# A change to a kernel

A Trainium2 kernel in raw Bass. Each change is traced through the code before it is run; then its result is given, and at the end why.

## The inputs

The reference program's inputs, by name, type and shape:

~~~text
x: float32 [4, 512, 512]
ctx_2048: float32 [4, 1024, 512]
mask_BxS2_bf1: bool [4, 1024]
L0_attn_wq_comp: float32 [512, 128]
L0_attn_wq_up: float32 [128, 2048]
L0_attn_wk: float32 [512, 128]
L0_attn_wv: float32 [512, 128]
L0_attn_q_norm_w: float32 [128]
L0_attn_k_norm_w: float32 [128]
L0_attn_sink_logit: float32 [16]
L0_attn_out_w1: float32 [4, 512, 512]
L0_attn_out_w2: float32 [2048, 512]
L0_xattn_Wq: float32 [512, 512]
L0_xattn_Wk: float32 [512, 128]
L0_xattn_Wv: float32 [512, 128]
L0_xattn_Wo: float32 [512, 512]
L0_ffn_w_gate: float32 [2048, 512]
L0_ffn_w_up: float32 [2048, 512]
L0_ffn_w_down: float32 [512, 2048]
~~~

## The kernel

This version passes the check below. Parts that the changes do not touch are left out, as marked.

~~~python
import concourse.bass as bass
from concourse import mybir
from contextlib import ExitStack
F32 = mybir.dt.float32
F32R = mybir.dt.float32r
BF16 = mybir.dt.bfloat16
U8 = mybir.dt.uint8
ALU = mybir.AluOpType
ACT = mybir.ActivationFunctionType
AXX = mybir.AxisListType.X
P = 128
B, T, D = 4, 512, 512
DC = D // P
TILES = B * T // P
TPB = T // P
H1 = 16
G1 = 4
GROUPS = H1 // G1
STEPS = TILES * GROUPS
SPB = TPB * GROUPS
ROT = 64
EPS_RMS = 1e-6
EPS_LN = 1e-5
QSCALE = 32 ** -0.5
F = 2048
FFN_CHUNKS = 24
MAGIC = 1.5 * 2.0 ** 23
EPS_Q = 1e-5
BIG = 1e30
def clear_semaphores(nc, sems):
    nums = sorted(s.num for s in sems)
    first = 0
    for k in range(1, len(nums) + 1):
        if k == len(nums) or nums[k] != nums[k - 1] + 1:
            nc.gpsimd.sem_clear(range(nums[first], nums[k - 1] + 1))
            first = k
class CrossFetch:
    def __init__(self, nc, stack, shared, ctx_t, wq, wk, wv):
        def sem(name):
            return stack.enter_context(nc.semaphore("x_" + name))
# ... lines 41 to 50 left out
    def early(self, sp):
        ctx_t, wq, wk, wv = self.sources
        sp.dma_start(self.wk, wk.rearrange("(c p) n -> p c n", p=P)).then_inc(self.wk_in, 16)
        for j in range(2):
            sp.dma_start(self.ctxT[:, j], ctx_t[0, :, j * 512:(j + 1) * 512].rearrange("(c p) n -> p c n", p=P)).then_inc(self.ctx_in[j], 16)
        sp.dma_start(self.wq, wq.rearrange("(c p) n -> p c n", p=P)).then_inc(self.wq_in, 16)
        sp.dma_start(self.wv, wv.rearrange("(c p) n -> p c n", p=P)).then_inc(self.wv_in, 16)
    def late(self, sp, x1_rows):
        for i in range(TPB):
            sp.dma_start(self.xt[:, i, :], x1_rows[i * P:(i + 1) * P, :]).then_inc(self.x1_in[i], 16)
def decoder_layer(nc, ins, out):
    x1 = nc.dram_tensor("x1_scratch", [B * T, D], F32, kind="Internal").ap()
    x2 = nc.dram_tensor("x2_scratch", [B * T, D], F32, kind="Internal").ap()
    ffn_quant = nc.dram_tensor("ffn_quant", [3, P, 8192], BF16, kind="Internal").ap()
    ffn_total = nc.dram_tensor("ffn_total", [3, P], F32, kind="Internal").ap()
    with ExitStack() as stack:
        shared = stack.enter_context(nc.sbuf_tensor("shared", [P, 9216], F32))
        ident = stack.enter_context(nc.sbuf_tensor("ident", [P, P], F32))
        ident_bf = stack.enter_context(nc.sbuf_tensor("ident_bf", [P, P], BF16))
        rows = stack.enter_context(nc.sbuf_tensor("rows", [P, 3, D], F32))
        x1_stored = [stack.enter_context(nc.semaphore(f"x1_stored{j}")) for j in range(2)]
        x2_stored = [stack.enter_context(nc.semaphore(f"x2_stored{j}")) for j in range(3)]
        w_mean = stack.enter_context(nc.sbuf_tensor("w_mean", [P, 3], F32))
        fetch = CrossFetch(nc, stack, shared, ins["ctx_2048"], ins["L0_xattn_Wq"], ins["L0_xattn_Wk"], ins["L0_xattn_Wv"])
        ffn_x = [shared[:, 8192 + j * D:8192 + (j + 1) * D] for j in range(2)]
        ffn_x_in = [stack.enter_context(nc.semaphore(f"ffn_x_in{j}")) for j in range(2)]
        ffn_in = [stack.enter_context(nc.semaphore(f"ffn_in{m}")) for m in range(3)]
# ... lines 78 to 87 left out
def phase_self_attention(nc, x_rows, x1_rows, wq_comp, wq_up, wk, wv, q_norm_w, k_norm_w, sink,
                         w1t, w2, c_rope, c_window, c_ident, shared, w_mean, ident, ident_bf, rows, x1_stored, ffn_w, ffn_quant, ffn_total, fetch):
    with ExitStack() as stack:
        def sb(name, shape, dt=F32):
            return stack.enter_context(nc.sbuf_tensor("a_" + name, shape, dt))
        def ps(name, shape=(P, 512)):
            return stack.enter_context(nc.psum_tensor("a_" + name, list(shape), F32))
        sems = []
        def sem(name):
            sems.append(stack.enter_context(nc.semaphore("a_" + name)))
            return sems[-1]
# ... lines 99 to 160 left out
        row_sum = sb("row_sum", [P, 2, G1])
        den = sb("den", [P, 2, G1])
        inv_den = sb("inv_den", [P, 2, G1])
        pT_hi = sb("pT_hi", [P, 2, G1 * P], F32R)
# ... lines 165 to 193 left out
        scores_made, s_max_ready, neg_max_ready = sem("scores_made"), sem("s_max_ready"), sem("neg_max_ready")
        sink_arg_ready, sink_exp_ready, exp_ready, den_ready, inv_ready, p_ready = (
            sem(n) for n in ("sink_arg_ready", "sink_exp_ready", "exp_ready", "den_ready", "inv_ready", "p_ready"))
        pT_made, pT_hi_ready, pT_lo_ready = sem("pT_made"), sem("pT_hi_ready"), sem("pT_lo_ready")
        a_made, aT_hi_ready, aT_lo_ready = sem("a_made"), sem("aT_hi_ready"), sem("aT_lo_ready")
# ... lines 199 to 206 left out
        CS = range(-9, STEPS + 3)
        def blocks(t):
            n4 = t % TPB
            return [n4 - 1, n4] if n4 else [n4]
        def tile_of(c, ahead):
            return (c + ahead) // 4 if (c + ahead) % 4 == 0 and 0 <= (c + ahead) // 4 < TILES else None
        def merged_heads(c):
            return range(4) if c == -8 else range(2 * (c + 9), 2 * (c + 9) + 2) if -8 < c < -1 else []
        def merge_bank(m):
            return (ps_s[:, 0:2, :], ps_s[:, 2:4, :], ps_pT[:, 0:1, :], ps_pT[:, 1:2, :])[m % 4].rearrange("p a n -> p (a n)")
# ... lines 217 to 221 left out
        def ffn_source(k):
            w, m = ffn_w[k // 8], k % 8
            if k // 8 < 2:
                return w[m // 2 * P:(m // 2 + 1) * P, m % 2 * 1024:(m % 2 + 1) * 1024]
            return w[2 * m * P:(2 * m + 2) * P, :].rearrange("(c p) n -> p c n", p=P)
        def chunk_view(buf, k):
            return buf.rearrange("p (c n) -> p c n", c=2) if k // 8 == 2 else buf
        def raw_part(m):
            at = rows[:, m - 5, :] if m >= 5 else work[:, m * 512:(m + 1) * 512]
            return at.rearrange("p (c n) -> p c n", c=DC)
# ... lines 232 to 235 left out
            def load_x(t):
                sp.dma_start(xt[:, t % XR1, :], x_rows[t * P:(t + 1) * P, :]).then_inc(x_in[t % XR1], 16)
            def load_merge(g):
                if g >= 2:
                    sp.wait_ge(w12_made, 4 * (g - 1))
                sp.dma_start(w1_raw[:, g % 2], w1t[g].rearrange("(c p) i -> p c i", p=P)).then_inc(w12_in[g % 2], 16)
                sp.dma_start(w2_raw[:, g % 2], w2[g * D:(g + 1) * D, :].rearrange("(c p) n -> p c n", p=P))\
                    .then_inc(w12_in[g % 2], 16)
# ... lines 244 to 258 left out
            def load_abs(k):
                if k == 0:
                    sp.wait_ge(w12_made, H1)
                if k >= 4:
                    sp.wait_ge(f_part_ready, k - 3)
                sp.dma_start(chunk_view(f_abs[:, k % 4, :], k), ffn_source(k)).then_inc(f_abs_in[k % 4], 16)
            def load_raw(k):
                if k >= 2:
                    sp.wait_ge(f_clip_ready, k - 1)
                sp.dma_start(chunk_view(f_raw[:, k % 2, :], k), ffn_source(k)).then_inc(f_raw_in[k % 2], 16)
            def store_quant(k):
                sp.wait_ge(f_quant_ready, k + 1)
                sp.dma_start(ffn_quant[k // 8, :, k % 8 * 1024:(k % 8 + 1) * 1024], f_quant[:, k % 2, :]).then_inc(f_stored[k % 2], 16)
            def store_sums(t):
                sp.wait_ge(f_sum_ready, t + 1)
                sp.dma_start(ffn_total[t:t + 1, :].rearrange("a p -> p a"), f_sum[:, t:t + 1]).then_inc(f_sum_out, 16)
            def load_sums(t):
                sp.wait_ge(f_sum_out, 16 * (t + 1))
                sp.dma_start(f_all[:, t, :], ffn_total[t:t + 1, :].broadcast_to([P, P])).then_inc(f_all_in, 16)
# ... lines 278 to 318 left out
            def split_part(m):
                act.wait_ge(part_in[m], 16)
                act.activation(parts[m][1], raw_part(m), ACT.Copy).then_inc(part_hi_ready, 1)
# ... lines 322 to 408 left out
        def _(dve):
# ... lines 410 to 415 left out
            def split_part(m):
                dve.wait_ge(part_hi_ready, m + 1)
                dve.tensor_tensor(out=parts[m][2], in0=raw_part(m), in1=parts[m][1].bitcast(F32), op=ALU.subtract)\
                    .then_inc(part_lo_ready, 1)
            for c in CS:
# ... lines 421 to 512 left out
                if 0 <= c < STEPS:
                    dve.wait_ge(den_ready, c + 1)
                    dve.reciprocal(inv_den[:, c % 2, :], den[:, c % 2, :]).then_inc(inv_ready, 1)
                if 0 <= c - 1 < STEPS:
                    k = c - 1
# ... lines 518 to 522 left out
        def _(pool):
            pool.wait_ge(const_ready, 4)
            pool.wait_ge(const_in, 96)
            def rotate(x, tmp, n4, heads, mul_ready, count, rope_ready):
                cos = rope[:, n4, 0:2, :].rearrange("p a c -> p (a c)").unsqueeze(1).to_broadcast([P, heads, ROT])
                nsin = rope[:, n4, 2:3, :].to_broadcast([P, heads, 32])
                psin = rope[:, n4, 3:4, :].to_broadcast([P, heads, 32])
                pool.tensor_tensor(out=tmp[:, :, 0, :], in0=x[:, :, 0:ROT], in1=cos, op=ALU.mult).then_inc(mul_ready, 1)
                pool.tensor_tensor(out=tmp[:, :, 1, 0:32], in0=x[:, :, 32:64], in1=nsin, op=ALU.mult).then_inc(mul_ready, 1)
                pool.tensor_tensor(out=tmp[:, :, 1, 32:64], in0=x[:, :, 0:32], in1=psin, op=ALU.mult).then_inc(mul_ready, 1)
                pool.wait_ge(mul_ready, count)
                pool.tensor_tensor(out=x[:, :, 0:ROT], in0=tmp[:, :, 0, :], in1=tmp[:, :, 1, :], op=ALU.add).then_inc(rope_ready, 1)
            for c in CS:
# ... lines 536 to 555 left out
                if 0 <= c < STEPS:
# ... lines 557 to 561 left out
                    pool.wait_ge(exp_ready, 4 * c + 4)
                    pool.tensor_tensor(out=den[:, c % 2, :], in0=row_sum[:, c % 2, :], in1=sink_exp[:, c % 2, :], op=ALU.add)\
                        .then_inc(den_ready, 1)
                    pool.wait_ge(inv_ready, c + 1)
                    pool.tensor_tensor(out=p[:, c % 2, :, 0:w], in0=p[:, c % 2, :, 0:w],
                                       in1=inv_den[:, c % 2, :].unsqueeze(2).to_broadcast([P, G1, w]), op=ALU.mult).then_inc(p_ready, 1)
# ... lines 568 to 573 left out
            def three(out_ap, hi, lo, rhs_hi, rhs_lo, start, stop):
                pe.matmul(out_ap, hi, rhs_hi, start=start, stop=False)
                pe.matmul(out_ap, hi, rhs_lo, start=False, stop=False)
                return pe.matmul(out_ap, lo, rhs_hi, start=False, stop=stop)
# ... lines 578 to 592 left out
            def queries_read(c):
                if 0 <= c + 1 < STEPS:
                    pe.wait_ge(qT_lo_ready, c + 2)
# ... lines 596 to 711 left out
HX, HPG, DH = 16, 4, 32
GX = HX // HPG
S = 1024
KB = S // P
MASKED = 2.0 ** 127
HEADS = B * HX
ROWS = 3 * DH
def phase_cross_attention(nc, x1_rows, x2_rows, ctx_t, mask, wo, c_slopes, c_slope_cols, c_key_rows, shared, ident, rows, x1_stored,
                          x2_stored, fetch, ffn_quant, ffn_in, ffn_x, ffn_x_in):
    with ExitStack() as stack:
        def sb(name, shape, dt=F32):
            return stack.enter_context(nc.sbuf_tensor("x_" + name, shape, dt))
        def ps(name, shape):
            return stack.enter_context(nc.psum_tensor("x_" + name, list(shape), F32))
        sems = []
        def sem(name):
            sems.append(stack.enter_context(nc.semaphore("x_" + name)))
            return sems[-1]
        half_neg = sb("half_neg", [P, TPB])
        slopes = sb("slopes", [P, HX])
        slope_cols = sb("slope_cols", [P, HX, 4])
        wq_sb, wk_sb, wv_sb, ctxT, xt = fetch.wq, fetch.wk, fetch.wv, fetch.ctxT, fetch.xt
        hT = sb("hT", [P, DC, T])
        wo_sb = sb("wo", [P, DC, D])
        mask_u8 = sb("mask_u8", [P, S], U8)
        mask_row = sb("mask_row", [P, 512])
        any_valid = sb("any_valid", [P, 2])
        stats = sb("stats", [P, TPB, 6])
        mv = sb("mv", [P, TPB, 2])
        ln_var = sb("ln_var", [P, TPB])
        ln_rstd = sb("ln_rstd", [P, TPB])
        ln_bias = sb("ln_bias", [P, TPB])
        q_hi = sb("q_hi", [P, T], F32R)
        q_lo = sb("q_lo", [P, T], F32R)
        k_hi = sb("k_hi", [P, S], F32R)
        k_lo = sb("k_lo", [P, S], F32R)
        Q = sb("Q", [P, HX, T], F32R)
        K = sb("K", [P, GX, S], F32R)
        V = sb("V", [P, 2, KB, GX, 3 * DH], F32R)
        maxes = sb("maxes", [P, 2, P])
        p = sb("p", [P, 3, 2, T])
        p_hi = sb("p_hi", [P, 4, 2, T], F32R)
        p_lo = sb("p_lo", [P, 3, 2, T], F32R)
        key_rows = p[:, 0:1, :, :].rearrange("p a j n -> p (a j n)")
        pv_lo = sb("pv_lo", [P, T])
        num = sb("num", [P, 2, T])
        den = sb("den", [P, 2, T])
        aT = sb("aT", [P, GX + 1, T])
        x1t = rows
        ps_a = ps("ps_a", (P, 2, 512))
        ps_b = ps("ps_b", (P, 2, 512))
        ps_o = [ps(f"ps_o{k}", (P, 512)) for k in range(2)]
        ps_j = ps("ps_j", (P, 512))
        ps_x = ps("ps_x", (P, 512))
        rows_in, cols_in = sem("rows_in"), sem("cols_in")
        wk_in, wv_in, wq_in, ctx_in, x1_in = fetch.wk_in, fetch.wv_in, fetch.wq_in, fetch.ctx_in, fetch.x1_in
        wo_in, mask_in = sem("wo_in"), sem("mask_in")
        res_in = [sem(f"res_in{j}") for j in range(3)]
        last_in, last_stored = sem("last_in"), sem("last_stored")
        q_spread = [sem(f"q_spread{g}") for g in range(GX)]
        k_spread = [sem(f"k_spread{g}") for g in range(GX)]
        ones_ready, half_ready, q_rows_ready, k_rows_ready, mask_ready, valid_ready = (
            sem(n) for n in ("ones_ready", "half_ready", "q_rows_ready", "k_rows_ready", "mask_ready", "valid_ready"))
        stats_ready, mv_ready, var_ready, rstd_ready, bias_ready, h_ready = (
            sem(n) for n in ("stats_ready", "mv_ready", "var_ready", "rstd_ready", "bias_ready", "h_ready"))
        first_k_made, first_k_hi_ready, first_k_lo_ready, first_norm_made, first_hT_ready, first_q_made, first_q_hi_ready, first_q_ready = (
            sem(n) for n in ("first_k_made", "first_k_hi_ready", "first_k_lo_ready", "first_norm_made", "first_hT_ready", "first_q_made",
                             "first_q_hi_ready", "first_q_ready"))
        first_heads_hi_ready, first_heads_dup_ready, first_heads_lo_ready = (
            sem(n) for n in ("first_heads_hi_ready", "first_heads_dup_ready", "first_heads_lo_ready"))
        job_made, job_hi_ready, job_read = sem("job_made"), sem("job_hi_ready"), sem("job_read")
        norm_made, norm_read = sem("norm_made"), sem("norm_read")
        a_ready, slope_ready, max_ready, max_made, max_row_ready = (
            sem(n) for n in ("a_ready", "slope_ready", "max_ready", "max_made", "max_row_ready"))
        b_ready, exp_ready, hi_ready, lo_ready, pv_done = (
            sem(n) for n in ("b_ready", "exp_ready", "hi_ready", "lo_ready", "pv_done"))
        o_copied, num_ready, inv_ready, aT_ready = (
            sem(n) for n in ("o_copied", "num_ready", "inv_ready", "aT_ready"))
        UNITS = [(c, r) for c in range(-2, HEADS + 1) for r in range(4)]
        ORDER = (("Q", 2, 0), ("Q", 3, 0), ("K", 0, 1), ("K", 1, 1), ("V", 0, 1), ("out", 0, -1), ("out", 1, -1), ("out", 2, -1),
                 ("out", 3, -1), ("Q", 0, 1), ("V", 1, 1), ("Q", 1, 1))
        pieces, finished, finished_at = {}, [], {}
        def add_job(u, job):
            for k in range(4):
                pieces[divmod(u + k, 4)] = job, k
            finished.append(job)
            finished_at[divmod(u + 3, 4)] = job
        add_job(-4, ("V", 0, 0))
        add_job(0, ("V", 1, 0))
        for b in range(B):
            for n, (name, i, later) in enumerate(ORDER):
                if 0 <= b + later < B:
                    add_job(4 * HX * b + 5 * (n + 1 if b == 0 and n < 5 else n), (name, i, b + later))
        def norm_of(c, r):
            b, hh = divmod(c, HX)
            i = hh - (2 if b else 3)
            return (i, b + 1) if r == 3 and 0 <= c < HEADS and 0 <= i < TPB and b + 1 < B else None
        def jobs_until(name, part, batch):
            return finished.index((name, part, batch)) + 1
        def unit_before(c, r):
            return (c, r - 1) if r else (c - 1, 3)
        def q_stage(g, b):
            return (p_hi[:, g, 0, :], p_lo[:, g, 0, :]) if b == 0 and g < 2 else (q_hi[:, :], q_lo[:, :])
        def scores_bank(n):
            return ps_b if n < 8 and n % 2 else ps_a
        def queries_spread(g, b):
            return 192 * (b + 1) - (96 if g == 0 else 0)
        def last_rows(i):
            return hT[:, 0, :] if i == 0 else x1t[:, (TPB * (B - 1) + i) % 3, :]
        stack.callback(clear_semaphores, nc, sems + fetch.sems + x1_stored)
        block = stack.enter_context(nc.Block())
        @block.sync
        def _(sp):
            def load_x1(b, i):
                sp.dma_start(xt[:, i, :], x1_rows[b * T + i * P:b * T + (i + 1) * P, :]).then_inc(x1_in[i], 16)
            def load_ctx(b, j):
                sp.dma_start(ctxT[:, j], ctx_t[b, :, j * 512:(j + 1) * 512].rearrange("(c p) n -> p c n", p=P))\
                    .then_inc(ctx_in[j], 16)
            def load_mask(b):
                sp.dma_start(mask_u8[:, :], mask[b:b + 1, :].broadcast_to([P, S])).then_inc(mask_in, 16)
            def load_residual(b, i):
                k = TPB * b + i
                if k >= 3:
                    sp.wait_ge(x2_stored[k % 3], 16 * (k // 3))
                sp.dma_start(x1t[:, k % 3, :], x1_rows[k * P:(k + 1) * P, :]).then_inc(res_in[k % 3], 16)
            def store_x2(b, i):
                k = TPB * b + i
                sp.wait_ge(job_read, jobs_until("out", i, b))
                sp.dma_start(x2_rows[k * P:(k + 1) * P, :], x1t[:, k % 3, :]).then_inc(x2_stored[k % 3], 16)
            def spread_keys(b, g):
                if b:
                    sp.wait_ge(job_read, jobs_until("K", 1, b))
                    sp.wait_ge(b_ready, 4 * (HX * (b - 1) + HPG * (g + 1)))
                else:
                    sp.wait_ge(first_k_lo_ready, 2)
                    sp.wait_ge(k_rows_ready, 2 if g else 1)
                sp.wait_ge(mask_ready, 2 * (b + 1))
                rows = slice(g * DH, (g + 1) * DH)
                sp.dma_start(K[0:DH, g, :].bitcast(F32), k_hi[rows, :].bitcast(F32)).then_inc(k_spread[g], 16)
                sp.dma_start(K[DH:2 * DH, g, :].bitcast(F32), k_lo[rows, :].bitcast(F32)).then_inc(k_spread[g], 16)
                sp.dma_start(K[2 * DH:3 * DH, g, :].bitcast(F32), k_hi[rows, :].bitcast(F32)).then_inc(k_spread[g], 16)
                for j in range(2):
                    sp.dma_start(K[ROWS + 2:ROWS + 3, g, j * 512:(j + 1) * 512].bitcast(F32), mask_row[32 * j:32 * j + 1, :])\
                        .then_inc(k_spread[g], 16)
            def spread_queries(b, g):
                if b or g >= 2:
# ... lines 858 to 860 left out
                if b:
                    sp.wait_ge(b_ready, 4 * (HX * (b - 1) + HPG * (g + 1)))
                hi, lo = q_stage(g, b)
                for j in range(2 if b == g == 0 else 0, HPG):
                    rows = slice(j * DH, (j + 1) * DH)
                    sp.dma_start(Q[0:DH, HPG * g + j, :].bitcast(F32), hi[rows, :].bitcast(F32)).then_inc(q_spread[g], 16)
                    sp.dma_start(Q[DH:2 * DH, HPG * g + j, :].bitcast(F32), hi[rows, :].bitcast(F32)).then_inc(q_spread[g], 16)
                    sp.dma_start(Q[2 * DH:3 * DH, HPG * g + j, :].bitcast(F32), lo[rows, :].bitcast(F32)).then_inc(q_spread[g], 16)
            load_mask(0)
            spread_keys(0, 0)
# ... lines 871 to 936 left out
        def _(act):
# ... lines 938 to 940 left out
            def normed(b, i):
                act.wait_ge(bias_ready, TPB * b + i + 1)
                act.activation(xt[:, i, :], xt[:, i, :], ACT.Identity, scale=ln_rstd[:, i:i + 1], bias=ln_bias[:, i:i + 1])\
                    .then_inc(h_ready, 1)
            def evacuate(name, i, b):
# ... lines 946 to 948 left out
                        for g in range(GX):
                            act.wait_ge(k_spread[g], 80 * b)
                    act.activation(k_hi[:, i * 512:(i + 1) * 512], ps_j[:, :], ACT.Copy).then_inc(job_hi_ready, 1)
                if name == "Q":
                    if b and i == 0:
                        act.wait_ge(q_spread[3], queries_spread(3, b - 1))
                    elif b or i == 3:
                        act.wait_ge(q_spread[i - 1], queries_spread(i - 1, b))
                    act.activation(q_hi[:, :], ps_j[:, :], ACT.Copy, scale=QSCALE).then_inc(job_hi_ready, 1)
                if name == "V":
                    if b >= 2:
                        act.wait_ge(pv_done, 4 * HX * (b - 1))
                    act.activation(V[:, b % 2, 4 * i:4 * i + 4, :, 0:DH], ps_j[:, :].rearrange("p (t g d) -> p t g d", g=GX, d=DH),
                                   ACT.Copy).then_inc(job_hi_ready, 1)
            def first_k(i):
                act.wait_ge(first_k_made, i + 1)
                act.activation(k_hi[:, i * 512:(i + 1) * 512], ps_b[:, i, :], ACT.Copy).then_inc(first_k_hi_ready, 1)
            def key_rows_of(groups):
                act.activation(K[ROWS:ROWS + 4, groups, :], key_rows[ROWS:ROWS + 4, :].unsqueeze(1).broadcast_to(
                    [4, groups.stop - groups.start, S]), ACT.Copy).then_inc(k_rows_ready, 1)
            first_k(0)
            act.wait_ge(rows_in, 32)
            key_rows_of(slice(0, 1))
            for i in range(TPB):
                normed(0, i)
            first_k(1)
            for i in range(TPB):
                act.wait_ge(first_norm_made, i + 1)
                bank = (ps_a[:, 0, :], ps_a[:, 1, :], ps_o[0][:, :], ps_o[1][:, :])[i]
                act.activation(hT[:, :, i * P:(i + 1) * P], bank.rearrange("p (c n) -> p c n", c=DC), ACT.Copy)\
                    .then_inc(first_hT_ready, 1)
            def first_q_hi(i):
                act.wait_ge(first_q_made, i + 1)
                act.activation(q_stage(i, 0)[0], (ps_j[:, :], ps_x[:, :])[i], ACT.Copy, scale=QSCALE).then_inc(first_q_hi_ready, 1)
            act.wait_ge(first_q_made, 1)
            for j in range(2):
                act.activation(Q[0:DH, j, :], ps_j[j * DH:(j + 1) * DH, :], ACT.Copy, scale=QSCALE).then_inc(first_heads_hi_ready, 1)
            for j in range(2):
                act.wait_ge(first_heads_hi_ready, j + 1)
                act.activation(Q[DH:2 * DH, j, :], Q[0:DH, j, :].bitcast(F32), ACT.Copy).then_inc(first_heads_dup_ready, 1)
            act.wait_ge(first_heads_lo_ready, 2)
            first_q_hi(0)
            key_rows_of(slice(1, GX))
            act.wait_ge(k_rows_ready, 2)
            for c, r in UNITS:
                v, b = 4 * c + r, c // HX
                work = 0 <= c < HEADS
                if work:
                    act.wait_ge(b_ready, v + 1)
                    if r == 0 and c % HX == 0:
                        act.wait_ge(valid_ready, b + 1)
                    if v >= 3:
                        act.wait_ge(lo_ready, v - 2)
                    act.activation(p[:, v % 3, :, :], ps_b[:, :, :], ACT.Exp, scale=any_valid[:, b % 2:b % 2 + 1]).then_inc(exp_ready, 1)
                done = finished_at.get(unit_before(c, r))
                if done and done[0] != "out":
                    evacuate(*done)
                if (c, r) == (-1, 0):
                    first_q_hi(1)
                if norm_of(*unit_before(c, r)):
                    i, later = norm_of(*unit_before(c, r))
                    act.wait_ge(norm_made, TPB * (later - 1) + i + 1)
                    act.activation(hT[:, :, i * P:(i + 1) * P], ps_x[:, :].rearrange("p (c n) -> p c n", c=DC), ACT.Copy)\
                        .then_inc(norm_read, 1)
                if r == 1 and norm_of(c, 3):
                    normed(norm_of(c, 3)[1], norm_of(c, 3)[0])
                if r == 3 and c >= 1:
                    k = c - 1
                    j, G = k % HPG, k // HPG
                    act.wait_ge(pv_done, 4 * c)
                    if k >= 1:
                        act.wait_ge(num_ready, k)
                    act.activation(pv_lo[0:DH, :], ps_o[k % 2][DH:2 * DH, :], ACT.Copy).then_inc(o_copied, 1)
                    if j == 0 and G >= 2:
                        act.wait_ge(aT_ready, G - 1)
                    act.activation(den[j * DH:(j + 1) * DH, G % 2, :], ps_o[k % 2][2 * DH:3 * DH, :], ACT.Copy).then_inc(o_copied, 1)
                if work:
                    act.wait_ge(exp_ready, v + 1)
                    if c:
                        act.wait_ge(pv_done, v - 3)
                    elif r < 2:
                        act.wait_ge(q_spread[r], queries_spread(r, 0))
                    act.activation(p_hi[:, r], p[:, v % 3], ACT.Copy).then_inc(hi_ready, 1)
        @block.vector
        def _(dve):
            dve.memset(half_neg[:, :], -0.5).then_inc(half_ready, 1)
            def statistics(b, i):
                k = TPB * b + i
                dve.wait_ge(x1_in[i], 16 * (b + 1))
                dve.bn_stats(out=stats[:, i, :], in_=xt[:, i, :]).then_inc(stats_ready, 1)
                dve.wait_ge(stats_ready, k + 1)
                dve.bn_aggr(out=mv[:, i, :], in_=stats[:, i, :]).then_inc(mv_ready, 1)
            def variances(b):
                dve.wait_ge(mv_ready, TPB * (b + 1))
                dve.tensor_scalar(ln_var[:, :], mv[:, :, 1], EPS_LN, None, ALU.add).then_inc(var_ready, 1)
            def biases(b):
                dve.wait_ge(rstd_ready, b + 1)
                for i in range(TPB):
                    dve.tensor_scalar(ln_bias[:, i:i + 1], mv[:, i, 0:1], ln_rstd[:, i:i + 1], -1.0, ALU.mult, ALU.mult)\
                        .then_inc(bias_ready, 1)
            def mask_to_row(b):
                dve.wait_ge(mask_in, 16 * (b + 1))
                if b:
                    for g in range(GX):
                        dve.wait_ge(k_spread[g], 80 * b)
                for j in range(2):
                    dve.tensor_scalar(mask_row[32 * j:32 * j + 1, :], mask_u8[32 * j:32 * j + 1, j * 512:(j + 1) * 512],
                                       MASKED, MASKED, ALU.mult, ALU.subtract).then_inc(mask_ready, 1)
            def valid(b):
                dve.wait_ge(mask_in, 16 * (b + 1))
                dve.tensor_reduce(out=any_valid[:, b % 2:b % 2 + 1], in_=mask_u8[:, :], axis=AXX, op=ALU.max).then_inc(valid_ready, 1)
            def evacuate(name, i, b):
                done = jobs_until(name, i, b)
                dve.wait_ge(job_made, done)
                if name == "K":
                    dve.wait_ge(job_hi_ready, highs_until[(name, i, b)])
                    cols = slice(i * 512, (i + 1) * 512)
                    dve.tensor_tensor(out=k_lo[:, cols], in0=ps_j[:, :], in1=k_hi[:, cols].bitcast(F32), op=ALU.subtract)\
                        .then_inc(job_read, 1)
                if name == "Q":
                    dve.wait_ge(job_hi_ready, highs_until[(name, i, b)])
                    dve.scalar_tensor_tensor(out=q_lo[:, :], in0=ps_j[:, :], scalar=QSCALE, in1=q_hi[:, :].bitcast(F32),
                                             op0=ALU.mult, op1=ALU.subtract).then_inc(job_read, 1)
                if name == "V":
                    dve.wait_ge(job_hi_ready, highs_until[(name, i, b)])
                    at = V[:, b % 2, 4 * i:4 * i + 4, :, :]
                    dve.tensor_tensor(out=at[:, :, :, DH:2 * DH],
                                      in0=ps_j[:, :].rearrange("p (t g d) -> p t g d", g=GX, d=DH),
                                      in1=at[:, :, :, 0:DH].bitcast(F32), op=ALU.subtract).then_inc(job_read, 1)
                if name == "out":
                    residual(ps_j, TPB * b + i)
            def residual(bank, k):
                dve.wait_ge(res_in[k % 3], 16 * (k // 3 + 1))
                dve.tensor_tensor(out=x1t[:, k % 3, :], in0=bank[:, :], in1=x1t[:, k % 3, :], op=ALU.add).then_inc(job_read, 1)
            def last_residual(bank, i):
                k = TPB * (B - 1) + i
                if i:
                    dve.wait_ge(res_in[k % 3], 16 * 5)
                else:
                    dve.wait_ge(last_in, 16)
                dve.tensor_tensor(out=last_rows(i), in0=bank, in1=last_rows(i), op=ALU.add).then_inc(job_read, 1)
            def slope_columns(c):
                if c >= 2:
                    dve.wait_ge(max_made, c - 1)
                at = maxes[:, c % 2, :].rearrange("p (j a) -> p j a", a=32)
                dve.tensor_reduce(out=at[:, :, 0:3], in_=slope_cols[:, c % HX, 0:3].unsqueeze(1).broadcast_to([P, TPB, 3]).unsqueeze(3),
                                  axis=AXX, op=ALU.max).then_inc(slope_ready, 1)
            def numerator(k):
                j, G = k % HPG, k // HPG
                dve.wait_ge(o_copied, 2 * k + 2)
                if j == 0 and G >= 2:
                    dve.wait_ge(aT_ready, G - 1)
                dve.tensor_tensor(out=num[j * DH:(j + 1) * DH, G % 2, :], in0=ps_o[k % 2][0:DH, :], in1=pv_lo[0:DH, :], op=ALU.add)\
                    .then_inc(num_ready, 1)
            def inverse(G, k):
                if k == 0:
                    dve.wait_ge(o_copied, 2 * HPG * (G + 1))
                part = den[:, G % 2, k * P:(k + 1) * P]
                dve.reciprocal(part, part).then_inc(inv_ready, 1)
            highs, highs_until = 0, {}
            for done in finished:
                if done[0] in ("K", "Q", "V"):
                    highs += 1
                    highs_until[done] = highs
            def first_k(i):
                dve.wait_ge(first_k_made, i + 1)
                dve.wait_ge(first_k_hi_ready, i + 1)
                cols = slice(i * 512, (i + 1) * 512)
                dve.tensor_tensor(out=k_lo[:, cols], in0=ps_b[:, i, :], in1=k_hi[:, cols].bitcast(F32), op=ALU.subtract)\
                    .then_inc(first_k_lo_ready, 1)
            for i in range(TPB):
                statistics(0, i)
            variances(0)
            first_k(0)
            biases(0)
            mask_to_row(0)
            first_k(1)
            valid(0)
            dve.wait_ge(cols_in, 16)
            dve.wait_ge(ones_ready, 1)
            for c in range(2):
                slope_columns(c)
            dve.wait_ge(rows_in, 32)
            dve.tensor_copy(Q[ROWS:ROWS + 4, 0:HPG, :], slopes[ROWS:ROWS + 4, 0:HPG].unsqueeze(2).broadcast_to([4, HPG, T]))\
                .then_inc(q_rows_ready, 1)
            def first_q_lo(i):
                hi, lo = q_stage(i, 0)
                dve.wait_ge(first_q_hi_ready, i + 1)
                dve.scalar_tensor_tensor(out=lo, in0=(ps_j[:, :], ps_x[:, :])[i], scalar=QSCALE, in1=hi.bitcast(F32),
                                         op0=ALU.mult, op1=ALU.subtract).then_inc(first_q_ready, 1)
            dve.wait_ge(first_q_made, 1)
            for j in range(2):
                dve.wait_ge(first_heads_hi_ready, j + 1)
                dve.scalar_tensor_tensor(out=Q[2 * DH:3 * DH, j, :], in0=ps_j[j * DH:(j + 1) * DH, :], scalar=QSCALE,
                                         in1=Q[0:DH, j, :].bitcast(F32), op0=ALU.mult, op1=ALU.subtract).then_inc(first_heads_lo_ready, 1)
            first_q_lo(0)
            for c, r in UNITS:
                b, hh = c // HX, c % HX
                if 0 <= c + 2 < HEADS:
                    h2, n = (c + 2) % HX, 4 * (c + 2) + r
                    dve.wait_ge(a_ready, n + 1)
                    if c >= 0 and r == 0:
                        dve.wait_ge(max_made, c + 1)
                    dve.tensor_reduce(out=maxes[:, c % 2, 32 * r + 3:32 * r + 4], in_=scores_bank(n)[:, :, :], axis=mybir.AxisListType.XY,
                                      op=ALU.max).then_inc(max_ready, 1)
                done = finished_at.get(unit_before(c, r))
                if (c, r) == (-1, 0):
                    first_q_lo(1)
                if done:
                    evacuate(*done)
                if r == 1 and c >= 2:
                    numerator(c - 2)
                if r == 2 and 0 <= c + 1 < HEADS:
                    dve.wait_ge(max_made, c + 2)
                    for j in range(TPB):
                        dve.tensor_copy(Q[ROWS:ROWS + 4, (c + 1) % HX, j * P:(j + 1) * P], ps_x[32 * j:32 * j + 4, 0:P])\
                            .then_inc(max_row_ready, 1)
                if r == 3 and 2 <= c + 3 < HEADS:
                    slope_columns(c + 3)
                if r == 3 and c >= 5:
                    inverse((c - 5) // HPG, (c - 5) % HPG)
                if 0 <= c < HEADS:
                    first = 0 if b else 1
                    if b + 1 < B and hh == first:
                        statistics(b + 1, r)
# ... lines 1174 to 1182 left out
            for k in range(4):
                inverse(HEADS // HPG - 1, k)
            for i in range(TPB):
                dve.wait_ge(job_made, len(finished) + i + 1)
                last_residual((ps_j[:, :], ps_x[:, :], ps_a[:, 0, :], ps_a[:, 1, :])[i], i)
        @block.gpsimd
        def _(pool):
            def deviations(b):
                pool.wait_ge(var_ready, b + 1)
                pool.tensor_tensor(out=ln_rstd[:, :], in0=ln_var[:, :], in1=half_neg[:, :], op=ALU.pow).then_inc(rstd_ready, 1)
            def normalise(G):
                pool.wait_ge(num_ready, HPG * (G + 1))
                pool.wait_ge(inv_ready, 4 * (G + 1))
                if G >= GX + 1:
                    pool.wait_ge(job_made, jobs_until("out", 3, (G - GX - 1) // GX))
                pool.tensor_tensor(out=aT[:, G % (GX + 1), :], in0=num[:, G % 2, :], in1=den[:, G % 2, :], op=ALU.mult).then_inc(aT_ready, 1)
            pool.memset(maxes[:, :, :], 0.0).then_inc(ones_ready, 1)
            pool.memset(V[:, :, :, :, 2 * DH:].bitcast(F32), 1.0).then_inc(ones_ready, 1)
            pool.wait_ge(half_ready, 1)
            deviations(0)
# ... lines 1203 to 1205 left out
            pool.wait_ge(valid_ready, 1)
            pool.tensor_copy(Q[ROWS:ROWS + 4, HPG:, :], slopes[ROWS:ROWS + 4, HPG:].unsqueeze(2).broadcast_to([4, HX - HPG, T]))\
                .then_inc(q_rows_ready, 1)
            pool.wait_ge(q_rows_ready, 2)
            for c, r in UNITS:
                v, b, hh = 4 * c + r, c // HX, c % HX
                if 0 <= c < HEADS:
                    pool.wait_ge(hi_ready, v + 1)
                    if v >= 3:
                        pool.wait_ge(pv_done, v - 2)
                    else:
                        pool.wait_ge(q_spread[1], queries_spread(1, 0))
                    pool.tensor_tensor(out=p_lo[:, v % 3], in0=p[:, v % 3], in1=p_hi[:, r].bitcast(F32), op=ALU.subtract).then_inc(lo_ready, 1)
                if r == 3 and c >= 8 and c % HPG == 0:
                    normalise((c - 8) // HPG)
                if 0 <= c < HEADS and b + 1 < B and (hh, r) == (1 if b else 2, 0):
                    deviations(b + 1)
            normalise(HEADS // HPG - 1)
        @block.tensor
        def _(pe):
            def piece(name, i, b, r):
# ... lines 1227 to 1239 left out
                if name == "out":
                    if r == 0 and i == 0:
                        pe.wait_ge(aT_ready, GX * (b + 1))
                    if r == 0 and i == 0 and b == 0:
                        pe.wait_ge(wo_in, 16)
# ... lines 1245 to 1251 left out
            for i in range(TPB):
                bank = (ps_a[:, 0, :], ps_a[:, 1, :], ps_o[0][:, :], ps_o[1][:, :])[i]
                pe.wait_ge(h_ready, i + 1)
                for a in range(DC):
                    last = pe.transpose(bank[:, a * P:(a + 1) * P], xt[:, i, a * P:(a + 1) * P], ident[:, :])
                last.then_inc(first_norm_made, 1)
            pe.wait_ge(wq_in, 16)
            pe.wait_ge(first_hT_ready, TPB)
            for k in range(DC):
                last = pe.matmul(ps_j[:, :], wq_sb[:, k, 0:P], hT[:, k, :], start=(k == 0), stop=(k == DC - 1))
            last.then_inc(first_q_made, 1)
            pe.wait_ge(wv_in, 16)
            pe.wait_ge(q_rows_ready, 2)
            pe.wait_ge(first_heads_dup_ready, 1)
            pe.wait_ge(first_heads_lo_ready, 1)
            before = norms = 0
            for c, r in UNITS:
                v, b, hh = 4 * c + r, c // HX, c % HX
                g = hh // HPG
                if 0 <= c < HEADS:
                    if r == 0:
                        pe.wait_ge(max_row_ready, TPB * (c + 1))
                    if v:
                        pe.wait_ge(exp_ready, v)
                    else:
                        pe.wait_ge(max_ready, 8)
                    for j in range(2):
                        kb = 2 * r + j
                        last = pe.matmul(ps_b[:, j, :], K[0:ROWS + 4, g, kb * P:(kb + 1) * P], Q[0:ROWS + 4, hh, :],
                                         start=True, stop=True)
                    last.then_inc(b_ready, 1)
                if 0 <= c + 2 < HEADS:
                    h2, b2, n = (c + 2) % HX, (c + 2) // HX, 4 * (c + 2) + r
                    g2 = h2 // HPG
                    if r == 0 and h2 % HPG == 0:
                        if n:
                            pe.wait_ge(q_spread[g2], queries_spread(g2, b2))
                        pe.wait_ge(k_spread[g2], 80 * (b2 + 1))
                    if n == 0:
                        pe.wait_ge(first_k_lo_ready, 2)
                    if n == 4:
                        pe.wait_ge(first_heads_dup_ready, 2)
                        pe.wait_ge(first_heads_lo_ready, 2)
                    if n == 8:
                        pe.wait_ge(q_spread[0], queries_spread(0, 0))
                    if n >= 2:
                        pe.wait_ge(max_ready, n if n > 8 else n - 1)
                    for j in range(2):
                        last = pe.matmul(scores_bank(n)[:, j, :], Q[0:ROWS + 3, h2, r * P:(r + 1) * P], K[0:ROWS + 3, g2, j * 512:(j + 1) * 512],
                                         start=True, stop=True)
                    last.then_inc(a_ready, 1)
                if c == -2:
                    last = pe.matmul(ps_x[:, :], wq_sb[:, r, P:2 * P], hT[:, r, :], start=(r == 0), stop=(r == DC - 1))
                    if r == DC - 1:
                        last.then_inc(first_q_made, 1)
                if r == 1 and 0 <= c + 1 < HEADS:
                    pe.wait_ge(max_ready, 4 * (c + 2))
                    pe.wait_ge(slope_ready, c + 2)
                    if c >= 0:
                        pe.wait_ge(max_row_ready, TPB * (c + 1))
                    else:
                        pe.wait_ge(first_q_ready, 2)
                    if norm_of(c, 3) or norm_of(c - 1, 3):
                        pe.wait_ge(norm_read, norms)
                    pe.transpose(ps_x[:, 0:P], maxes[:, (c + 1) % 2, :], ident[:, :]).then_inc(max_made, 1)
                w = v - 3
                if 0 <= w < 4 * HEADS:
                    kw, rw = divmod(w, 4)
                    bw, gw = kw // HX, (kw % HX) // HPG
                    if rw == 0 and kw >= 2:
                        pe.wait_ge(o_copied, 2 * (kw - 1))
                        pe.wait_ge(num_ready, kw - 1)
                    if w == 0:
                        pe.wait_ge(ones_ready, 2)
                    if rw in (0, 2) and kw % HX == 0:
                        pe.wait_ge(job_read, jobs_until("V", rw // 2, bw))
                    bank = ps_o[kw % 2]
                    pe.wait_ge(lo_ready, w + 1)
                    for j in range(2):
                        vs = V[:, bw % 2, 2 * rw + j, gw, :]
                        pe.matmul(bank[0:ROWS, :], vs, p_hi[:, rw, j], start=(rw == 0 and j == 0), stop=False)
                        last = pe.matmul(bank[0:ROWS, :], vs, p_lo[:, w % 3, j], start=False, stop=(rw == 3 and j == 1))
                    last.then_inc(pv_done, 1)
                if (c, r) in pieces:
                    job, k = pieces[(c, r)]
                    if k == 0:
                        if before:
                            pe.wait_ge(job_read, before)
                        else:
                            pe.wait_ge(first_q_ready, 1)
                    last = piece(*job, k)
                    if k == 3:
                        last.then_inc(job_made, 1)
                        before += 1
                if norm_of(c, r):
                    i, later = norm_of(c, r)
                    pe.wait_ge(h_ready, TPB * later + i + 1)
                    pe.wait_ge(max_row_ready, TPB * (c + 2))
                    if i == 0:
                        pe.wait_ge(job_made, jobs_until("Q", 3, later - 1))
                    for a in range(DC):
                        last = pe.transpose(ps_x[:, a * P:(a + 1) * P], xt[:, i, a * P:(a + 1) * P], ident[:, :])
                    last.then_inc(norm_made, 1)
                    norms += 1
            banks = (ps_j[:, :], ps_x[:, :], ps_a[:, 0, :], ps_a[:, 1, :])
            pe.wait_ge(job_read, before)
            pe.wait_ge(max_row_ready, TPB * HEADS)
            pe.wait_ge(max_ready, 4 * HEADS)
            for k in range(GX):
                G = GX * (B - 1) + k
                pe.wait_ge(aT_ready, G + 1)
                for i in range(TPB):
                    last = pe.matmul(banks[i], aT[:, G % (GX + 1), i * P:(i + 1) * P], wo_sb[:, k, :], start=(k == 0), stop=(k == GX - 1))
                    if k == GX - 1:
                        last.then_inc(job_made, 1)
FC = F // P
QB = 128.0
HB = 256
XR = 7
NQ = TILES * 4
def phase_feed_forward(nc, x2_rows, out_rows, c_had, shared, ident, ident_bf, x2_stored, w_mean, ffn_quant, ffn_in, ffn_x, ffn_x_in):
    with ExitStack() as stack:
        def sb(name, shape, dt=F32):
            return stack.enter_context(nc.sbuf_tensor("f_" + name, shape, dt))
        def ps(name, shape, dt=F32):
            return stack.enter_context(nc.psum_tensor("f_" + name, list(shape), dt))
        sems = []
        def sem(name):
            sems.append(stack.enter_context(nc.semaphore("f_" + name)))
            return sems[-1]
        half_neg = sb("half_neg", [P, 1])
        had_raw = sb("had_raw", [P, 2, HB])
        had = sb("had", [P, 2, HB], F32R)
        wg = shared[:, 0:4096].bitcast(BF16).rearrange("p (c n) -> p c n", c=DC)
        wu = shared[:, 4096:8192].bitcast(BF16).rearrange("p (c n) -> p c n", c=DC)
        wd = sb("wd", [P, FC, D], BF16)
        warm = sb("warm", [P, 1])
        x_rest = sb("x_rest", [P, XR - 2, D])
        xt = ffn_x + [x_rest[:, j, :] for j in range(XR - 2)]
        y_out = sb("y_out", [P, 2, D])
        stats = sb("stats", [P, 6])
# ... lines 1393 to 1440 left out
        def quarter(c, lag):
            return divmod(c - lag, 4) if 0 <= c - lag < NQ else None
        VECTOR_TILES = (0, TILES - 1)
# ... lines 1444 to 1457 left out
        def between_halves(eng, n, half):
            eng.wait_ge(fA_ready, 4 * (n + 1))
            if n >= 2:
                eng.wait_ge(fT_made, 4 * (n - 1))
            eng.tensor_tensor(out=fB[:, n % 2, half * 1024:(half + 1) * 1024], in0=fA[:, 0:1024], in1=fA[:, 1024:],
                               op=ALU.subtract if half else ALU.add).then_inc(fB_ready, 1)
# ... lines 1464 to 1484 left out
            def quantise(m, half):
                part = zr[:, m % 2, half * 1024:(half + 1) * 1024]
                act.activation(part, part, ACT.Copy, scale=z_max[:, 3:4], bias=MAGIC).then_inc(z_round_ready, 1)
                act.wait_ge(z_round_ready, 2 * m + half + 1)
                if m >= 1:
                    act.wait_ge(zqT_made, 2 * (m - 1) + half + 1)
                act.activation(zq[:, half * 1024:(half + 1) * 1024], part, ACT.Relu, scale=-1.0, bias=clip_bias[:, :])\
                    .then_inc(zq_ready, 1)
# ... lines 1493 to 1744 left out
def kernel(**inputs):
# ... lines 1746 to 1752 left out
    for name, a in {**inputs, **shape_constants()}.items():
# ... lines 1754 to 1756 left out
        ins[name] = nc.dram_tensor("in_" + name, a.shape, mybir.dt.from_np(a.dtype), kind="ExternalInput").ap()
    out = nc.dram_tensor("out", (B, T, D), F32, kind="ExternalOutput").ap()
# ... lines 1759 to 1762 left out
~~~

## The check

Each version is built for the chip and then run in the instruction-level simulator with its race detector on. The run must end, and the outputs must be finite and agree with the reference within bounds. A version can fail by a data race, a semaphore race, a deadlock, NaN or inf, wrong values, a read of memory that it has not written, or a refusal by the build. The simulator fills memory that was never written with NaN and refuses most reads of bytes that still belong to an earlier tile.

## Change 1, to the kernel above

~~~diff
--- before.py
+++ after.py
@@ -785,8 +785,8 @@
             sem(n) for n in ("a_ready", "slope_ready", "max_ready", "max_made", "max_row_ready"))
         b_ready, exp_ready, hi_ready, lo_ready, pv_done = (
             sem(n) for n in ("b_ready", "exp_ready", "hi_ready", "lo_ready", "pv_done"))
-        o_copied, num_ready, inv_ready, aT_ready = (
-            sem(n) for n in ("o_copied", "num_ready", "inv_ready", "aT_ready"))
+        o_copied, den_copied, num_ready, inv_ready, aT_ready = (
+            sem(n) for n in ("o_copied", "den_copied", "num_ready", "inv_ready", "aT_ready"))
         UNITS = [(c, r) for c in range(-2, HEADS + 1) for r in range(4)]
         ORDER = (("Q", 2, 0), ("Q", 3, 0), ("K", 0, 1), ("K", 1, 1), ("V", 0, 1), ("out", 0, -1), ("out", 1, -1), ("out", 2, -1),
                  ("out", 3, -1), ("Q", 0, 1), ("V", 1, 1), ("Q", 1, 1))
@@ -1014,14 +1014,10 @@
                     normed(norm_of(c, 3)[1], norm_of(c, 3)[0])
                 if r == 3 and c >= 1:
                     k = c - 1
-                    j, G = k % HPG, k // HPG
                     act.wait_ge(pv_done, 4 * c)
                     if k >= 1:
                         act.wait_ge(num_ready, k)
                     act.activation(pv_lo[0:DH, :], ps_o[k % 2][DH:2 * DH, :], ACT.Copy).then_inc(o_copied, 1)
-                    if j == 0 and G >= 2:
-                        act.wait_ge(aT_ready, G - 1)
-                    act.activation(den[j * DH:(j + 1) * DH, G % 2, :], ps_o[k % 2][2 * DH:3 * DH, :], ACT.Copy).then_inc(o_copied, 1)
                 if work:
                     act.wait_ge(exp_ready, v + 1)
                     if c:
@@ -1095,14 +1091,16 @@
                                   axis=AXX, op=ALU.max).then_inc(slope_ready, 1)
             def numerator(k):
                 j, G = k % HPG, k // HPG
-                dve.wait_ge(o_copied, 2 * k + 2)
+                dve.wait_ge(pv_done, 4 * k + 4)
                 if j == 0 and G >= 2:
                     dve.wait_ge(aT_ready, G - 1)
+                dve.tensor_copy(den[j * DH:(j + 1) * DH, G % 2, :], ps_o[k % 2][2 * DH:3 * DH, :]).then_inc(den_copied, 1)
+                dve.wait_ge(o_copied, k + 1)
                 dve.tensor_tensor(out=num[j * DH:(j + 1) * DH, G % 2, :], in0=ps_o[k % 2][0:DH, :], in1=pv_lo[0:DH, :], op=ALU.add)\
                     .then_inc(num_ready, 1)
             def inverse(G, k):
                 if k == 0:
-                    dve.wait_ge(o_copied, 2 * HPG * (G + 1))
+                    dve.wait_ge(den_copied, HPG * (G + 1))
                 part = den[:, G % 2, k * P:(k + 1) * P]
                 dve.reciprocal(part, part).then_inc(inv_ready, 1)
             highs, highs_until = 0, {}
@@ -1319,8 +1317,9 @@
                     kw, rw = divmod(w, 4)
                     bw, gw = kw // HX, (kw % HX) // HPG
                     if rw == 0 and kw >= 2:
-                        pe.wait_ge(o_copied, 2 * (kw - 1))
+                        pe.wait_ge(o_copied, kw - 1)
                         pe.wait_ge(num_ready, kw - 1)
+                        pe.wait_ge(den_copied, kw - 1)
                     if w == 0:
                         pe.wait_ge(ones_ready, 2)
                     if rw in (0, 2) and kw % HX == 0:
~~~

### Trace

1. The diff, hunk by hunk.
 - Hunk 1: a semaphore `den_copied` is made beside `o_copied`; five names unpack five `sem(n)`.
 - Hunk 2 (ACT, `r == 3 and c >= 1`): the copy `ps_o[k % 2][2 * DH:3 * DH]` to `den` goes, with its `o_copied` increment, its `aT_ready` wait, and the line setting `j, G`. `pv_lo` remains.
 - Hunk 3 (DVE, `numerator`, `inverse`): `numerator` waits `pv_done` 4k+4, copies to `den` itself with `den_copied`, then waits `o_copied` k+1. `inverse` waits on `den_copied`.
 - Hunk 4 (PE): before a bank is reused, `o_copied`, `num_ready` and `den_copied` must each reach kw-1.

2. Hunk 1: does the new semaphore fit and get cleared? The printed cross-attention list comes to about 60 with it, plus the fetch and shared ones, against the 256 per NeuronCore that the Trainium skill's overview page gives. `sem()` appends it to `sems`, which `clear_semaphores` receives. The prefix gives `x_den_copied`, a name that no printed line uses otherwise. It closes here.

3. Hunk 2: are the removed `j` and `G` still used on ACT? The remaining lines of that block use `k` only: `pv_done` 4c, `num_ready` k, and `ps_o[k % 2][DH:2 * DH, :]`. The removed `aT_ready` wait protected only the `den` overwrite; `pv_lo` is protected by `act.wait_ge(num_ready, k)`, which stays and means numerator k-1 has read it.

4. Counts of `o_copied`. ACT now adds one per head: k=0 at c=1 gives 1, k=30 gives 31, k=63 at c=64 gives 64. `numerator(0)` waits 1, `numerator(30)` waits 31, `numerator(63)` waits 64. PE at kw=2 waits 1 (head 0), at kw=63 waits 62 (head 61). These match: the previous reader of bank kw%2 is head kw-2, and kw-1 counts through it. No printed line keeps the old factor of two. The DVE tail between 1174 and 1182 is left out; the verdict does not use it.

5. Who writes `den` before it is read? Only the DVE copy now. For G=0, heads 0 to 3 write partitions 0-31, 32-63, 64-95, 96-127 of `den[:, 0]`, raising `den_copied` to 4. `inverse(0, 0)` runs at c=5, r=3 and waits `HPG * 1` = 4; `numerator(3)` is issued at c=5, r=1, earlier on the same queue. For G=15 the wait is 64, which `numerator(63)` supplies. Pieces k=1..3 of `inverse` come after the wait at k=0 on the same engine. The read after write on DVE therefore has a semaphore, which the Trainium skill's Vector engine page says is needed even on one engine.

6. Is `den` overwritten while POOL still reads it? `den[:, G % 2]` was read by `normalise(G-2)`, which increments `aT_ready` to G-1. `dve.wait_ge(aT_ready, G - 1)` at j=0 precedes the new copy, so the wait now serves both `den` and `num`. For G=2 it waits 1. `normalise(0)` itself waited `inv_ready` 4, so the in-place reciprocals are also finished. For j=1..3 the earlier wait on the same queue holds.

7. Is the PE write complete when DVE reads `ps_o`? `pv_done` 4k+4 is incremented by the last matmul of w=4k+3, the group's final one; k=0 needs 4. The old code reached the same order through ACT's `act.wait_ge(pv_done, 4 * c)` with c=k+1. The next write into that bank, w=4(k+2), waits `den_copied` k+1, `num_ready` k+1 and `o_copied` k+1. All three readers are thus finished before the bank is rewritten.

8. Can ACT and DVE now read one PSUM bank at once? Formerly `o_copied` 2k+2 kept DVE out until both ACT reads ended. Now ACT reads partitions 32-63 and DVE's copy reads 64-95 of `ps_o[k % 2]`, each waiting for `pv_done` 4k+4 and neither for the other in the tail. In the middle, DVE at (k+2, 1) has waited `a_ready`, behind a PE wait on an ACT exp issued after the `pv_lo` copy, so overlap is unlikely; at c=62 and later that `a_ready` wait disappears and overlap is possible.

9. Does that overlap collide? The Trainium skill's PSUM page makes the unit bank × 32-partition quadrant, reads against reads included, with different quadrants of one bank measured clean. Partitions 32-63 are quadrant 1 and 64-95 are quadrant 2. DVE's later `num` read is quadrant 0, and follows `o_copied` k+1 anyway. The passing code shows the same shape: ACT's `first_heads` read of `ps_j[32:64]` may run beside DVE's read of `ps_j[0:32]` after `first_heads_hi_ready` 1. Both are reads, so no data order is lost either.

10. Are the new operands legal? `tensor_copy` takes one fp32 PSUM input [32, 512] starting at partition 64 and writes [32, 512] of SBUF from partition 0, 32, 64 or 96. VectorE may read PSUM, one bank holds the 512 columns, and `num` moves between quadrants in the same way. `numerator`'s `tensor_tensor` still has one PSUM and one SBUF input, so the two-input quadrant hazard does not arise.

11. Could the new waits form a cycle? PE reaches w=4kw at unit (kw, 3), where it needs `den_copied` kw-1 from DVE at (kw, 1). That DVE step needs `pv_done` 4(kw-1), made at PE unit (kw-1, 2), `o_copied` kw-1 from ACT at (kw-1, 3), and `aT_ready` G-1 at j=0. For kw=10, head 8, G=2: `aT_ready` 1 is `normalise(0)` at POOL (8, 3), needing `inv_ready` 4 from DVE through (8, 3), both before DVE (10, 1). Each supplier precedes its consumer in the unit order. ACT has one wait fewer than before.

12. Are values changed? Both copies are fp32 to fp32 of the same rows, so the denominators are unchanged.

13. Weighing: no fault was found. The riskiest new access is DVE's read of `ps_o[k % 2][2 * DH:3 * DH, :]` unordered with ACT's `pv_lo` read; the separate quadrants close it, and `pe.wait_ge(den_copied, kw - 1)` closes its reuse by PE. The forecast is a pass, with some doubt for a detector that checks whole banks.

Verdict before the run: it passes the check (chance of passing: 90 in 100).

### Result

The version passed the check. It also gave the right result on a Trainium2 chip.

## Why change 1 passed

A near version deadlocked:

~~~text
DeadlockException: Deadlock detected!
simulate(): machine quiescent with 6 timeline(s) still parked — deadlock:
  Core 0: PE waits for ACT, ACT waits for PE.
  Core 0: PE is stuck at I-14557 (EventSemaphore, just before kernel.py:1331): x_o_copied (Sem200) is 3 and must be >= 4. ACT I-10039 (Activation, kernel.py:1020) would add 1, but comes 20 instructions after I-10007, where ACT is stuck; 60 more instructions would add to it.
[cut]
~~~

From that version to this one:

~~~diff
--- before.py
+++ after.py
@@ -1318,5 +1318,5 @@
                     bw, gw = kw // HX, (kw % HX) // HPG
                     if rw == 0 and kw >= 2:
-                        pe.wait_ge(o_copied, 2 * (kw - 1))
+                        pe.wait_ge(o_copied, kw - 1)
                         pe.wait_ge(num_ready, kw - 1)
                         pe.wait_ge(den_copied, kw - 1)
~~~

The change makes `o_copied` count one copy per head instead of two, so every wait on it must be recounted; the riskiest is PE's guard before a `ps_o` bank is reused. In this version it reads `pe.wait_ge(o_copied, kw - 1)`. Head kw-2 last used that bank, and its copy is the (kw-1)-th increment. The removed `den` read is covered by `den_copied` kw-1, raised by DVE's own copy, and the `num` read by `num_ready`.

The near version kept `2 * (kw - 1)`. At kw=2 it asks for 2, which head 1's copy still supplies. At kw=3 it asks for 4, but PE stands at unit (3, 3), and ACT has copied only heads 0 to 2. The message agrees: `x_o_copied` "is 3 and must be >= 4". The fourth increment is head 3's, which needs `pv_done` 16 from matmuls that PE issues after this wait. ACT is parked earlier, likely on `b_ready` 17, which PE also has yet to make. The 3 reached, the 1 awaited and "60 more" give 64, one per head. The rule, that a threshold must be reachable by increments not behind the wait, comes from code and message.

DVE's `den` read may meet ACT's `pv_lo` read in one bank, but in different 32-partition quadrants, which the Trainium skill's PSUM page measured clean.

The trace in hindsight. The forecast was right. Step 4 decided it: it recounted `o_copied` at one per head, matched `kw - 1` to the bank's previous reader, and found that no printed line keeps the factor of two, which is exactly the near version's fault. Step 11 adds the order of suppliers. No step that the verdict rests on is false, but the remark in step 4 that the verdict does not use the left-out DVE tail is: the printed loop stops at `numerator(62)`, so the counts of 64 in steps 4 and 5 depend on a call of `numerator(63)` in left-out lines. The run settles the doubt in step 13 about a detector that checks whole banks: it raised no complaint. The stated correct chip run agrees with the quadrant rule, but does not show that the two reads ever overlapped.

To carry over. When a change moves one of two increments per trip to another engine's semaphore, recount every wait on the old semaphore, in each consumer, and check that the threshold is reachable by increments that do not sit behind the wait.
